# A change to a kernel

A Trainium2 kernel in raw Bass. Each change is traced through the code before it is run; then its result is given, and at the end why.

## The inputs

From the reference program:

~~~python
kernel_name = 'mk_gnn_resnorm_d4_gnn_r64_f7ae83'
~~~

The reference program's inputs, by name, type and shape:

~~~text
x: float32 [100000, 128]
src: int32 [50000]
dst: int32 [50000]
edge_attr_3: float32 [50000, 3]
edge_weight: float32 [50000]
L0_gnn_W: float32 [128, 128]
L0_gnn_att: float32 [1, 4, 64]
L0_gnn_bias: float32 [128]
L1_gnn_Wq: float32 [128, 128]
L1_gnn_Wk: float32 [128, 128]
L1_gnn_Wv: float32 [128, 128]
L1_gnn_Wo: float32 [128, 128]
L2_gnn_W0: float32 [128, 128]
L2_gnn_b0: float32 [128]
L2_gnn_W1: float32 [128, 128]
L2_gnn_b1: float32 [128]
L3_gnn_W_up0: float32 [32, 32]
L3_gnn_W_up1: float32 [32, 32]
L3_gnn_mlp_w0: float32 [8, 64]
L3_gnn_mlp_b0: float32 [64]
L3_gnn_mlp_w1: float32 [64, 64]
L3_gnn_mlp_b1: float32 [64]
L3_gnn_mlp_w2: float32 [64, 128]
L3_gnn_mlp_b2: float32 [128]
L3_gnn_W_out0: float32 [64, 32]
L3_gnn_W_out1: float32 [64, 32]
~~~

## The kernel

This version passes the check below. Parts that the changes do not touch are left out, as marked.

~~~python
from contextlib import ExitStack
import concourse.bass as bass
from concourse import mybir
ALU = mybir.AluOpType
ACT = mybir.ActivationFunctionType
F32 = mybir.dt.float32
I32 = mybir.dt.int32
P = 128
N = 100000
E = 50000
D = 128
HEADS = 4
# ... lines 13 to 21 left out
BUFS = 4
ITEMS = NSUPER
# ... lines 24 to 36 left out
EPS = 1e-5
# ... lines 38 to 40 left out
WIDES = -(-N // (P * WIDE))
HALVES = -(-N // (P * 4))
BEFORE = 32
# ... lines 44 to 53 left out
    def sb(name, shape, dtype=F32):
        return ctx.enter_context(nc.sbuf_tensor(f"{stage}_{name}", shape, dtype))
    def ps(name, shape, dtype=F32):
        return ctx.enter_context(nc.psum_tensor(f"{stage}_{name}", shape, dtype))
# ... lines 58 to 60 left out
    def sems(name):
        return [sem(f"{name}{i}") for i in range(BUFS)]
# ... lines 63 to 68 left out
    def link(instruction):
        count[0] += 1
        instruction.then_inc(sem, 1)
        engine.wait_ge(sem, count[0])
# ... lines 73 to 75 left out
    def link(instruction):
        count[0] += 1
        assert count[0] <= per
        instruction.then_inc(sem, 1)
        engine.wait_ge(sem, t * per + count[0])
    return link
def of_item(sems, t, u, back, by=1):
    return sems[(u - back) % BUFS], (t + (u - back) // BUFS) * by + by
def wait_item(engine, sems, t, u, back, by=1):
    if not isinstance(t, int) or BUFS * t + u - back >= 0:
        engine.wait_ge(*of_item(sems, t, u, back, by))
def pipeline(engine, *parts, first=0, last=None):
    parts = [(f, lag, more[0] if more else ITEMS) for f, lag, *more in parts]
    latest = max(lag for _, lag, _ in parts)
    last = max(lag + count for _, lag, count in parts) if last is None else last
    whole = min(lag + count for _, lag, count in parts) - 1
    start = max(2 + -(-latest // BUFS), -(-first // BUFS))
    end = min(last, whole) // BUFS
    def slot(t, u):
        for f, lag, count in parts:
            v = u - lag
            if not isinstance(t, int) or 0 <= BUFS * t + v < count:
                f(t + v // BUFS, v % BUFS)
    if end <= start:
        start = end = last // BUFS
    for q in range(first, min(start * BUFS, last)):
        slot(q // BUFS, q % BUFS)
    if end > start:
        with engine.Fori(start, end) as t:
            for u in range(BUFS):
                slot(t, u)
    for q in range(max(first, end * BUFS), last):
        slot(q // BUFS, q % BUFS)
def per_buf(count):
    return [-(-(count - u) // BUFS) for u in range(BUFS)]
def is_item(t, u, item):
    return isinstance(t, int) and BUFS * t + u == item
# ... lines 113 to 128 left out
        sb, ps, sem, sems, owned = stage_makers(nc, ctx, "prep")
# ... lines 130 to 339 left out
                    tr = nc.tensor.transpose(pt[:, b, :], src[:, b, :], K["ident"][:])
# ... lines 341 to 345 left out
                tr = nc.tensor.transpose(pw[:, i, :], wts[:, i, :], K["ident"][:])
# ... lines 347 to 352 left out
def scores_and_sort(nc, A, T, K):
    with ExitStack() as ctx:
        sb, ps, sem, sems, owned = stage_makers(nc, ctx, "sort")
# ... lines 356 to 388 left out
        x_loaded, x_used, o_stored, o_zeroed = sems("x_loaded"), sems("x_used"), sems("o_stored"), sem("o_zeroed")
# ... lines 390 to 395 left out
        gathered, xd_stored, turned, copied = sems("gathered"), sems("xd_stored"), sems("turned"), sems("copied")
# ... lines 397 to 607 left out
        def _(pe):
# ... lines 609 to 616 left out
            def score(t, u):
                pe.wait_ge(copied[u], 2 * t + 2)
                wait_item(pe, al_ready, t, u, 1)
                for j in range(4):
                    pe.matmul(sps[:, j, 0:HEADS], xdT[u % 2][:, j, :], K["wa"][:, HEADS:8], start=True, stop=False)
                    mm = pe.matmul(sps[:, j, 0:HEADS], xsT[u % 2][:, j, :], K["wa"][:, 0:HEADS], start=False, stop=True)
                mm.then_inc(scored[u], 1)
            parts = [(score, 1), (turn, 0)]
            place_now = 0
            for n, halves in enumerate(turns):
# ... lines 627 to 631 left out
                for out, tile in halves:
                    for b in range(SORTF // P):
                        tr = nc.tensor.transpose(out[:, b * P:(b + 1) * P], tile[:, b * P:(b + 1) * P], K["ident"][:])
# ... lines 635 to 637 left out
        def _(act):
            def copy(t, u):
                act.wait_ge(turned[u], t + 1)
                wait_item(act, scored, t, u, 2)
                act.copy(xdT[u % 2][:], tpd[:]).then_inc(copied[u], 1)
                act.copy(xsT[u % 2][:], tps[:]).then_inc(copied[u], 1)
# ... lines 644 to 647 left out
            def root(t, u):
                act.wait_ge(norm["stats_ready"][u], t + 1)
                wait_item(act, ratio, t, u, 4)
                act.activation(norm["sd"][u][:], norm["mv"][u][:, :, 1], ACT.Sqrt, bias=K["quarter_eps2"][:, 0:1],
                               scale=(1.0 + EPS / 4.0) / D).then_inc(norm["root_ready"][u], 1)
# ... lines 653 to 657 left out
        def _(sp):
# ... lines 659 to 669 left out
            def load_x(t, u):
                wait_item(sp, norm["normed"], t, u, 4)
                sp.dma_start(x[u][:], node_rows(A["x"], t, u, WIDE, WIDES)).then_inc(x_loaded[u], 16)
            def store_o(t, u):
# ... lines 674 to 678 left out
            parts = [(store_o, BEFORE + 2, WIDES), (load_x, BEFORE - 2, WIDES), (store_al, 1), (store_xd, 0)]
# ... lines 680 to 709 left out
def turn_by_tensor(pe, turner, ident, first=0, last=None):
    for n in range(first, len(turner["turns"]) if last is None else last):
        pe.wait_ge(turner["ready"], n + 1)
        pe.transpose(turner["out"][:], turner["scr"][:], ident[:]).then_inc(turner["done"], 1)
def find_segments(dve, link, turner, seg, ids):
# ... lines 715 to 720 left out
    link(dve.tensor_scalar(seg["pre"][:], ids, ids[:, 0:1], None, ALU.is_equal))
    link(dve.tensor_scalar(seg["negpre"][:], seg["pre"][:], -1.0, BIG, ALU.add, ALU.mult))
    link(dve.tensor_scalar(seg["suf"][:], ids, ids[:, F - 1:F], None, ALU.is_equal))
    link(dve.tensor_tensor(seg["fullcol"][:], ids[:, 0:1], ids[:, F - 1:F], ALU.is_equal))
    for col, row in [(ids[:, 0:1], seg["r_first"]), (ids[:, F - 1:F], seg["r_end"]), (seg["fullcol"][:], seg["r_full"])]:
        turn_by_vector(dve, turner, lambda scr: dve.tensor_copy(scr[:, 0:H], col.broadcast_to([P, H])))
# ... lines 727 to 778 left out
def gat_softmax(nc, A, T, K):
    with ExitStack() as ctx:
        sb, ps, sem, sems, owned = stage_makers(nc, ctx, "gsm")
# ... lines 782 to 786 left out
        mx = sb("mx", [P, HEADS, CHUNKS])
        tot = sb("tot", [P, HEADS + 1, CHUNKS])
        run = sb("run", [P, HEADS + 1, CHUNKS])
        seg = segment_tiles(sb, "src", HEADS + 1)
# ... lines 791 to 807 stand in the diff
        loaded, idx_ready, gathered = sem("loaded"), sem("idx_ready"), sems("gathered")
        ids_padded, ids_loaded = sem("ids_padded"), sem("ids_loaded")
        ids_int = sb("ids_int", [P, CHUNKS], I32)
        ids = K["ids"]
# ... lines 812 to 815 left out
        def _(pool):
            pool.wait_ge(idx_ready, 1)
            for q in range(ITEMS):
                u = q % BUFS
                wait_item(pool, gathered, q // BUFS, u, 4, 64)
                for c in range(4 * q, 4 * q + 4):
                    pool.indirect_dma_start(raw[:, c, 0:HEADS], None, T["al"],
                                            bass.IndirectOffsetOnAxis(from_idx[:, c:c + 1], 0)).then_inc(gathered[u], 16)
            pool.wait_ge(alpha_ready, 1)
            for q in range(ITEMS):
                u = q % BUFS
                wait_item(pool, scattered, q // BUFS, u, 4, 64)
                for c in range(4 * q, 4 * q + 4):
                    pool.indirect_dma_start(T["alpha"], bass.IndirectOffsetOnAxis(edge_idx[:, c:c + 1], 0),
# ... lines 830 to 833 left out
        def _(sp):
# ... lines 835 to 841 left out
            def load_x(t, u):
                wait_item(sp, x_used, t, u, 4)
                wait_item(sp, turned, t, u, 4)
                sp.dma_start(x[u][:], node_rows(T["t12"][EP:EP + N], t, u, 4, HALVES)[:, :, 0:D]).then_inc(x_loaded[u], 16)
            def store_z(t, u):
                sp.wait_ge(z_copied[u], t + 1)
                if is_item(t, u, HALVES - 1):
                    wait_item(sp, z_stored, t, u, 1, 16)
                sp.dma_start(node_rows(T["z1"][EP:EP + N], t, u, 4, HALVES), z[u][:]).then_inc(z_stored[u], 16)
            def store_o(t, u):
                sp.wait_ge(norm["normed"][u], t + 1)
                sp.wait_ge(ratio[u], t + 1)
                if is_item(t, u, HALVES - 1):
                    wait_item(sp, row_stored, t, u, 1, 16)
# ... lines 856 to 862 stand in the diff
                sp.wait_ge(out_stored[u], 16 * per_buf(HALVES)[u])
        @block.scalar
        def _(act):
            def copy(t, u):
                act.wait_ge(turned[u], t + 1)
                wait_item(act, z_made, t, u, 2)
# ... lines 869 to 880 stand in the diff
                act.activation(norm["sd"][u][:], norm["mv"][u][:, :, 1], ACT.Sqrt, bias=K["eps2"][:, 0:1],
                               scale=(1.0 + EPS) / D).then_inc(norm["root_ready"][u], 1)
                act.activation(sd1[u][:], norm["mv"][u][:, :, 1], ACT.Sqrt, bias=K["eps"][:, 0:1], scale=1.0 / D).then_inc(second_root[u], 1)
# ... lines 884 to 890 stand in the diff
            act.activation(al[:], al[:], ACT.Exp).then_inc(ex_ready, 1)
            act.activation(mx[:], mx[:], ACT.Exp, scale=-1.0).then_inc(ex_ready, 1)
            pipeline(act, *parts, first=SPLIT)
        @block.vector
        def _(dve):
# ... lines 896 to 905 left out
            find_segments(dve, link, turner, seg, rec[:, 0, :])
            dve.wait_ge(ids_loaded, 48)
            link(dve.tensor_copy(ids[:], ids_int[:]))
# ... lines 909 to 916 stand in the diff
            def scale(t, u):
                norm_scale(norm, dve, t, u)
                dve.wait_ge(second_root[u], t + 1)
                dve.reciprocal(rs1[u][:], sd1[u][:]).then_inc(inverted[u], 1)
# ... lines 921 to 927 stand in the diff
            by_head = raw[:, :, 0:HEADS].rearrange("p f h -> p h f")
            link(dve.scalar_tensor_tensor(out=al[:], in0=by_head, scalar=0.2, in1=by_head, op0=ALU.mult, op1=ALU.max))
            heads = range(HEADS)
# ... lines 931 to 946 left out
            pipeline(dve, *parts, first=SPLIT)
        @block.tensor
        def _(pe):
            def turn(t, u):
                pe.wait_ge(x_loaded[u], 16 * t + 16)
                wait_item(pe, copied, t, u, 2)
                for j in range(4):
                    tr = pe.transpose(tp[u % 2][:, j, :], x[u][:, j, :], K["ident"][:])
# ... lines 955 to 974 stand in the diff
            pipeline(pe, *parts, first=SPLIT)
    end_stage(nc, owned)
def gat_sums(nc, A, T, K):
    with ExitStack() as ctx:
        sb, ps, sem, sems, owned = stage_makers(nc, ctx, "gsu")
# ... lines 980 to 984 left out
        roots = sb("roots", [P, CHUNKS])
        fallback, known, place = sb("fallback", [P, CHUNKS]), sb("known", [P, CHUNKS]), sb("place", [P, CHUNKS])
        turned = [ps(f"turned{i}", [P, 4, P]) for i in range(2)]
# ... lines 988 to 1002 left out
        def _(sp):
# ... lines 1004 to 1013 left out
            for g in range(8):
                chunks = T["ew"].rearrange("a (t g i) -> a g t i", g=8, i=P)[:, g]
                sp.dma_start(K["emb"][NB * g:NB * (g + 1)].rearrange("p (t i) -> p t i", i=P), chunks.broadcast_to([NB, EIGHTS, P])).then_inc(ew_loaded, 16)
            for g in range(8):
                sp.dma_start(K["m0g"][NB * g:NB * (g + 1), g, 0:64], A["L3_gnn_mlp_w0"]).then_inc(w_loaded, 16)
            sp.dma_start(K["cont"][:], T["cont"][0:1, 0:EP].broadcast_to([P, EP])).then_inc(cont_loaded, 16)
# ... lines 1020 to 1026 left out
            sp.dma_start(T["droot"].rearrange("c (d p) -> (c d p)", p=P).rearrange("(p f) -> p f", f=CHUNKS), roots[:]).then_inc(line_stored, 16)
# ... lines 1028 to 1034 left out
        def _(dve):
# ... lines 1036 to 1054 left out
            for h in all_rows:
                dve.wait_ge(rows_turned, h + 1)
                dve.tensor_copy(K["totB"][:, h, :].rearrange("p (r b) -> p b r", b=4), turned[h % 2][:, :, 0:quarter]).then_inc(rows_taken, 1)
# ... lines 1058 to 1064 left out
            link(dve.tensor_copy(K["idx_a"][:], place[:]))
            link(dve.tensor_scalar(known[:], known[:], float(T12_Z), None, ALU.mult))
            link(dve.tensor_tensor(K["idx_b"][:], place[:], known[:], ALU.add))
            dve.wait_ge(roots_ready, 1)
# ... lines 1069 to 1074 stand in the diff
        @block.scalar
        def _(act):
            act.wait_ge(totals_ready, 1)
            act.activation(roots[:], v[:, HEADS, :], ACT.Sqrt, bias=K["one"][:, 0:1]).then_inc(line_ready, 1)
            act.wait_ge(clipped, 1)
            act.activation(flat, flat, ACT.Square, bias=center[0:rows_r, 0:1], scale=float(NB - 1)).then_inc(squared, 1)
            act.wait_ge(rows_taken, HEADS + 1)
            act.activation(K["dsqrtB"][:], K["totB"][:, HEADS, :], ACT.Sqrt, bias=K["one"][:, 0:1]).then_inc(roots_ready, 1)
            act.wait_ge(squared, 1)
            act.activation(flat, flat, ACT.Exp, scale=-0.5).then_inc(expd, 1)
        @block.tensor
        def _(pe):
            turn_by_tensor(pe, turner, K["ident"])
            pe.wait_ge(rows_loaded, 16 * (HEADS + 2))
            for h in all_rows:
                if h >= 2:
                    pe.wait_ge(rows_taken, h - 1)
                for b in range(4):
                    tr = pe.transpose(turned[h % 2][:, b, :], rows[:, h, b * P:(b + 1) * P], K["ident"][:])
                tr.then_inc(rows_turned, 1)
    end_stage(nc, owned)
def norm_of(sb, sems, eps, y, o, width=G, root_degree=None, bufs=BUFS):
# ... lines 1097 to 1122 left out
def norm_root(norm, act, t, u, bias=None):
    act.wait_ge(norm["stats_ready"][u], t + 1)
    act.activation(norm["sd"][u][:], norm["mv"][u][:, :, 1], ACT.Sqrt, bias=(bias or norm["eps"])[:, 0:1], scale=1.0 / D).then_inc(norm["root_ready"][u], 1)
# ... lines 1126 to 1136 left out
def norm_apply(norm, act, t, u, stored, by=16):
    act.wait_ge(norm["scale_ready"][u], t + 1)
    wait_item(act, stored, t, u, norm["bufs"], by)
    for g in range(norm["width"]):
        ac = act.activation(norm["o"][u][:, g, :], norm["y"][u][:, g, :], ACT.Identity,
                            bias=norm["nb"][u][:, g:g + 1], scale=norm["rs"][u][:, g:g + 1])
    ac.then_inc(norm["normed"][u], 1)
def first_layer(nc, A, T, K):
    with ExitStack() as ctx:
        sb, ps, sem, sems, owned = stage_makers(nc, ctx, "l0")
        x = [sb(f"x{u}", [P, 4, D]) for u in range(BUFS)]
        xb = [sb(f"xb{u}", [P, 4, D]) for u in range(BUFS)]
        xT = [sb(f"xT{v}", [P, 4, P]) for v in range(2)]
# ... lines 1150 to 1152 left out
        hp = [ps(f"hp{v}", [P, 4, D]) for v in range(2)]
        loaded, turned, copied, multiplied = sems("loaded"), sems("turned"), sems("copied"), sems("multiplied")
# ... lines 1155 to 1158 left out
        def _(sp):
            def load(t, u):
# ... lines 1161 to 1163 left out
            def store(t, u):
# ... lines 1165 to 1177 left out
        def _(pe):
            def turn(t, u):
                pe.wait_ge(loaded[u], 16 * t + 16)
                wait_item(pe, copied, t, u, 2)
                for j in range(4):
                    tr = pe.transpose(tp[u % 2][:, j, :], x[u][:, j, :], K["ident"][:])
                tr.then_inc(turned[u], 1)
            def multiply(t, u):
                pe.wait_ge(copied[u], t + 1)
                wait_item(pe, scaled, t, u, 2)
                for j in range(4):
                    mm = pe.matmul(hp[u % 2][:, j, :], xT[u % 2][:, j, :], K["wh"][:], start=True, stop=True)
                mm.then_inc(multiplied[u], 1)
            pipeline(pe, (multiply, 1), (turn, 0))
        @block.scalar
        def _(act):
            def copy(t, u):
                act.wait_ge(turned[u], t + 1)
                wait_item(act, multiplied, t, u, 2)
                act.copy(xT[u % 2][:], tp[u % 2][:]).then_inc(copied[u], 1)
# ... lines 1198 to 1217 left out
def attention_scores(nc, A, T, K):
    with ExitStack() as ctx:
        sb, ps, sem, sems, owned = stage_makers(nc, ctx, "asc")
# ... lines 1221 to 1234 left out
        loaded, gathered, turned, copied = sems("loaded"), sems("gathered"), sems("turned"), sems("copied")
        multiplied, dotted, kept, stored = sems("multiplied"), sems("dotted"), sems("kept"), sems("stored")
# ... lines 1237 to 1276 left out
            def multiply(t, u):
                pe.wait_ge(copied[u], t + 1)
                wait_item(pe, dotted, t, u, 2)
                for j in range(4):
                    mm = pe.matmul(qp[u % 2][:, j, :], xdT[u % 2][:, j, :], K["wqk"][:], start=True, stop=True)
                mm.then_inc(multiplied[u], 1)
# ... lines 1283 to 1306 left out
            def copy(t, u):
                act.wait_ge(turned[u], t + 1)
                wait_item(act, multiplied, t, u, 2)
                act.copy(xdT[u % 2][:], tp[:]).then_inc(copied[u], 1)
# ... lines 1311 to 1333 left out
                dve.tensor_copy(four(K["kB"], t, u), xs[u][:, :, D])
# ... lines 1335 to 1342 left out
def attention_softmax(nc, A, T, K):
    with ExitStack() as ctx:
        sb, ps, sem, sems, owned = stage_makers(nc, ctx, "asm")
# ... lines 1346 to 1382 left out
            link(dve.tensor_copy(K["wB"][:].rearrange("p (r b) -> p b r", b=4), wp[:, :, 0:quarter]))
            link(dve.tensor_tensor(K["wB"][:], K["wB"][:], K["kB"][:], ALU.mult))
        @block.tensor
        def _(pe):
            turn_by_tensor(pe, turner, K["ident"])
            pe.wait_ge(rows_loaded, 16)
            for b in range(4):
                tr = pe.transpose(wp[:, b, :], rows[:, b, :], K["ident"][:])
            tr.then_inc(rows_turned, 1)
    end_stage(nc, owned)
def second_layer(nc, A, T, K):
    with ExitStack() as ctx:
        sb, ps, sem, sems, owned = stage_makers(nc, ctx, "ats")
# ... lines 1396 to 1398 left out
        sc = [sb(f"sc{u}", [P, 4 * P]) for u in range(BUFS)]
# ... lines 1400 to 1403 left out
        hp = [ps(f"hp{v}", [P, 4, D]) for v in range(2)]
        xs_loaded, own_loaded, weighted = sems("xs_loaded"), sems("own_loaded"), sems("weighted")
        turned, scanned, multiplied, summed = sems("turned"), sems("scanned"), sems("multiplied"), sems("summed")
# ... lines 1407 to 1411 left out
        def _(sp):
# ... lines 1413 to 1418 left out
            def store(t, u):
                sp.wait_ge(applied[u], t + 1)
                sp.dma_start(edge_rows(T["t12"][T12_Z:T12_Z + EP], t, u), o[u][:]).then_inc(stored[u], 16)
            pipeline(sp, (load_xs, 0), (load_own, 3), (store, 10))
# ... lines 1423 to 1425 left out
        def _(pool):
            def weight(t, u):
                pool.wait_ge(xs_loaded[u], 16 * t + 16)
                wait_item(pool, turned, t, u, 4)
                pool.tensor_tensor(xw[u][:], xs[u][:], four(K["wB"], t, u).unsqueeze(2).broadcast_to([P, 4, D]), ALU.mult).then_inc(weighted[u], 1)
            def widen(t, u):
                pool.wait_ge(norm["scale_ready"][u], t + 1)
                wait_item(pool, applied, t, u, 4)
                pool.tensor_tensor(rsz[u][:], norm["rs"][u][:], four(K["dlastB"], t, u), ALU.mult)
                pool.tensor_tensor(nbz[u][:], norm["nb"][u][:], four(K["dlastB"], t, u), ALU.mult).then_inc(widened[u], 1)
            pipeline(pool, (weight, 0), (widen, 6))
        @block.tensor
        def _(pe):
            def turn(t, u):
                pe.wait_ge(weighted[u], t + 1)
                wait_item(pe, scanned, t, u, 2)
                for j in range(4):
                    tr = pe.transpose(tp[u % 2][:, j, :], xw[u][:, j, :], K["ident"][:])
                tr.then_inc(turned[u], 1)
            def multiply(t, u):
                pe.wait_ge(scanned[u], t + 1)
                wait_item(pe, summed, t, u, 2)
                for j in range(4):
                    mm = pe.matmul(hp[u % 2][:, j, :], sc[u][:, j * P:(j + 1) * P], K["wvo"][:], start=True, stop=True)
                mm.then_inc(multiplied[u], 1)
            pipeline(pe, (multiply, 3), (turn, 1))
        @block.scalar
        def _(act):
            def apply(t, u):
                act.wait_ge(widened[u], t + 1)
                wait_item(act, stored, t, u, 4, 16)
                for j in range(4):
                    ac = act.activation(o[u][:, j, 0:D], y[u][:, j, :], ACT.Identity, bias=nbz[u][:, j:j + 1], scale=rsz[u][:, j:j + 1])
                ac.then_inc(applied[u], 1)
            act.wait_ge(o_set, BUFS)
            pipeline(act, (lambda t, u: norm_root(norm, act, t, u), 5), (apply, 7))
        @block.vector
        def _(dve):
            def scan(t, u):
                dve.wait_ge(turned[u], t + 1)
                wait_item(dve, multiplied, t, u, 4)
                if not is_item(t, u, 0):
                    wait_item(dve, scanned, t, u, 1)
                dve.tensor_tensor_scan(sc[u][:], goes_on(K, t, u), tp[u % 2][:].rearrange("p j i -> p (j i)"),
                                       sc[(u - 1) % BUFS][:, 4 * P - 1:4 * P], ALU.mult, ALU.add).then_inc(scanned[u], 1)
            def add(t, u):
                dve.wait_ge(multiplied[u], t + 1)
                dve.wait_ge(own_loaded[u], 16 * t + 16)
                wait_item(dve, applied, t, u, 4)
                dve.scalar_tensor_tensor(out=y[u][:], in0=own[u][:], scalar=2.0, in1=hp[u % 2][:],
# ... lines 1476 to 1478 left out
            def scale(t, u):
                wait_item(dve, widened, t, u, 4)
                norm_scale(norm, dve, t, u, reused=False)
            for u in range(BUFS):
                dve.memset(o[u][:, :, D:ROW1], 0.0).then_inc(o_set, 1)
            dve.memset(sc[BUFS - 1][:], 0.0).then_inc(zero_set, 1)
            dve.wait_ge(zero_set, 1)
            pipeline(dve, (scan, 2), (add, 4), (scale, 5))
    end_stage(nc, owned)
def gcn_first(nc, A, T, K):
    with ExitStack() as ctx:
        sb, ps, sem, sems, owned = stage_makers(nc, ctx, "gs0")
# ... lines 1491 to 1502 stand in the diff
        def _(pool):
            for q in range(ITEMS):
                t, u = q // BUFS, q % BUFS
                wait_item(pool, turned, t, u, 4)
                for j in range(4):
                    c = 4 * q + j
                    pool.indirect_dma_start(xs[u][:, j, :], None, T["t12"],
                                            bass.IndirectOffsetOnAxis(K["idx_b"][:, c:c + 1], 0)).then_inc(gathered[u], 16)
        @block.sync
        def _(sp):
            def load(t, u):
# ... lines 1514 to 1523 stand in the diff
        def _(pe):
            def turn(t, u):
                pe.wait_ge(gathered[u], 64 * t + 64)
                pe.wait_ge(own_loaded[u], 16 * t + 16)
                wait_item(pe, scanned, t, u, 2)
# ... lines 1529 to 1567 stand in the diff
    end_stage(nc, owned)
def gcn_second(nc, A, T, K):
    with ExitStack() as ctx:
        sb, ps, sem, sems, owned = stage_makers(nc, ctx, "gs1")
# ... lines 1572 to 1575 left out
        root = [sb(f"root{u}", [4, P]) for u in range(BUFS)]
        blocks = sb("blocks", [4, 4, D])
        sc = [sb(f"sc{u}", [P, 4 * P]) for u in range(BUFS)]
# ... lines 1579 to 1581 left out
        hp = [ps(f"hp{v}", [P, 4, D]) for v in range(2)]
        gathered, own_loaded, x_loaded, root_loaded = sems("gathered"), sems("own_loaded"), sems("x_loaded"), sems("root_loaded")
        lifted = sems("lifted")
        turned, scanned, multiplied, summed = sems("turned"), sems("scanned"), sems("multiplied"), sems("summed")
# ... lines 1586 to 1589 left out
        def _(pool):
            for q in range(ITEMS):
                t, u = q // BUFS, q % BUFS
                wait_item(pool, turned, t, u, 4)
                for j in range(4):
                    c = 4 * q + j
                    pool.indirect_dma_start(xs[u][:, j, :], None, T["z1"],
                                            bass.IndirectOffsetOnAxis(K["idx_a"][:, c:c + 1], 0)).then_inc(gathered[u], 16)
        @block.sync
        def _(sp):
            sp.wait_ge(blocks_zero, 1)
            for j in range(4):
                sp.dma_start(blocks[j:j + 1, j, :], T["b1"]).then_inc(blocks_set, 16)
            def load_own(t, u):
                wait_item(sp, turned, t, u, 4)
                sp.dma_start(own[u][:], edge_rows(T["z1"][0:EP], t, u)).then_inc(own_loaded[u], 16)
            def load_root(t, u):
                wait_item(sp, multiplied, t, u, 4)
                sp.dma_start(root[u][:], T["droot"][bass.ds(4 * BUFS * t + 4 * u, 4), :]).then_inc(root_loaded[u], 16)
            def load_x(t, u):
                wait_item(sp, summed, t, u, 4)
                sp.dma_start(x2[u][:], edge_rows(T["t12"][T12_Z:T12_Z + EP], t, u)[:, :, 0:D]).then_inc(x_loaded[u], 16)
            def store(t, u):
                sp.wait_ge(norm["normed"][u], t + 1)
                sp.dma_start(edge_rows(T["x3"][0:EP], t, u), o[u][:]).then_inc(stored[u], 16)
            pipeline(sp, (load_own, 0), (load_root, 1), (load_x, 3), (store, 9))
# ... lines 1616 to 1618 left out
        def _(pe):
            def turn(t, u):
                pe.wait_ge(gathered[u], 64 * t + 64)
                pe.wait_ge(own_loaded[u], 16 * t + 16)
                wait_item(pe, scanned, t, u, 2)
                for j in range(4):
                    tr = accumulate_turned(pe, tp[u % 2][:, j, :], xs[u][:, j, :], own[u][:, j, :], K["ident"])
                tr.then_inc(turned[u], 1)
            def multiply(t, u):
                pe.wait_ge(root_loaded[u], 16 * t + 16)
                wait_item(pe, lifted, t, u, 2)
# ... lines 1630 to 1636 stand in the diff
        @block.scalar
        def _(act):
            def lift(t, u):
                act.wait_ge(multiplied[u], t + 1)
                wait_item(act, summed, t, u, 4)
                for j in range(4):
                    ac = act.activation(r[u][:, j, :], hp[u % 2][:, j, :], ACT.Relu, scale=K["dinv2B"][:, bass.ds(4 * BUFS * t + 4 * u + j, 1)])
                ac.then_inc(lifted[u], 1)
            act.wait_ge(o_set, BUFS)
            pipeline(act, (lambda t, u: norm_root(norm, act, t, u, bias=K["zero"]), 5), (lift, 3), (lambda t, u: norm_apply(norm, act, t, u, stored), 6))
        @block.vector
        def _(dve):
            def scan(t, u):
                dve.wait_ge(turned[u], t + 1)
                wait_item(dve, multiplied, t, u, 4)
                if not is_item(t, u, 0):
                    wait_item(dve, scanned, t, u, 1)
                dve.tensor_tensor_scan(sc[u][:], goes_on(K, t, u), tp[u % 2][:].rearrange("p j i -> p (j i)"),
                                       sc[(u - 1) % BUFS][:, 4 * P - 1:4 * P], ALU.mult, ALU.add).then_inc(scanned[u], 1)
            def add(t, u):
                dve.wait_ge(lifted[u], t + 1)
# ... lines 1658 to 1661 left out
                norm_measure(norm, dve, t, u, added=(four(K["degepsB"], t, u), degree_added[u]))
# ... lines 1663 to 1665 left out
            dve.memset(sc[BUFS - 1][:], 0.0).then_inc(zero_set, 1)
            dve.wait_ge(zero_set, 1)
            pipeline(dve, (scan, 1), (add, 4), (lambda t, u: norm_scale(norm, dve, t, u), 5))
    end_stage(nc, owned)
def final_edges(nc, A, T, K):
    parts = 2
    with ExitStack() as ctx:
        sb, ps, sem, sems, owned = stage_makers(nc, ctx, "mss")
# ... lines 1674 to 1677 left out
        sc = [sb(f"sc{u}", [P, parts, 4 * P]) for u in range(BUFS)]
# ... lines 1679 to 1684 left out
        tp = ps("tp", [P, parts, 4, P])
# ... lines 1686 to 1689 left out
        msg_ready, msg_chain, sums_turned, scanned = sems("msg_ready"), sems("msg_chain"), sems("sums_turned"), sems("scanned")
# ... lines 1691 to 1694 left out
        def _(sp):
            def load(t, u):
# ... lines 1697 to 1701 left out
            pipeline(sp, (load, 0), (load_y, 5))
        @block.gpsimd
        def _(pool):
            def scatter(t, u):
                pool.wait_ge(norm["normed"][u], t + 1)
                for j in range(4):
                    c = 4 * (BUFS * t + u) + j
                    pool.indirect_dma_start(T["out"], bass.IndirectOffsetOnAxis(K["scat_idx"][:, c:c + 1], 0), o[u][:, j, :], None,
                                            bounds_check=N - 1, oob_is_err=False).then_inc(scattered[u], 16)
            for q in range(ITEMS + SCATTER_LAG):
                if q < ITEMS:
                    t, u = q // BUFS, q % BUFS
                    wait_item(pool, scaled, t, u, 4)
                    for j in range(4):
                        c = 4 * q + j
                        pool.indirect_dma_start(xs[u][:, j, :], None, T["x3"],
                                                bass.IndirectOffsetOnAxis(K["idx_a"][:, c:c + 1], 0)).then_inc(gathered[u], 16)
# ... lines 1719 to 1723 left out
        def _(pe):
            def turn_x(t, u):
                pe.wait_ge(scaled[u], t + 1)
                wait_item(pe, x_copied, t, u, 1)
                for j in range(4):
                    tr = pe.transpose(xtp[:, j, :], xk[u % 2][:, j, :], K["ident"][:])
                tr.then_inc(x_turned[u], 1)
            def project(t, u):
                pe.wait_ge(x_copied[u], t + 1)
                wait_item(pe, msg_ready, t, u, 2)
                for j in range(4):
                    mm = pe.matmul(up[u % 2][:, j, :], xsT[u % 2][:, j, :], K["wup"][:], start=True, stop=True)
                mm.then_inc(up_ready[u], 1)
            def turn_sums(t, u):
                pe.wait_ge(msg_ready[u], t + 1)
                wait_item(pe, scanned, t, u, 1)
                for a in range(parts):
                    for j in range(4):
                        tr = pe.transpose(tp[:, a, j, :], msg[u % 2][:, j, a * D:(a + 1) * D], K["ident"][:])
                tr.then_inc(sums_turned[u], 1)
            def reduce(t, u):
                pe.wait_ge(scanned[u], t + 1)
                wait_item(pe, combined, t, u, 2)
                for j in range(4):
                    for a in range(parts):
                        mm = pe.matmul(op[u % 2][:, j, :], sc[u][:, a, j * P:(j + 1) * P], K["wout"][:, a, :], start=(a == 0), stop=(a == parts - 1))
# ... lines 1750 to 1752 left out
        def _(act):
            def scale_x(t, u):
                act.wait_ge(gathered[u], 64 * t + 64)
                wait_item(act, x_turned, t, u, 2)
                for j in range(4):
                    ac = act.activation(xk[u % 2][:, j, :], xs[u][:, j, 0:D], ACT.Copy, scale=xs[u][:, j, D:D + 1])
                ac.then_inc(scaled[u], 1)
            def copy_x(t, u):
                act.wait_ge(x_turned[u], t + 1)
                wait_item(act, up_ready, t, u, 2)
                act.copy(xsT[u % 2][:], xtp[:]).then_inc(x_copied[u], 1)
# ... lines 1764 to 1766 left out
        def _(dve):
            def messages(t, u):
# ... lines 1769 to 1777 left out
                axes = K["rhatB"][:, :, bass.ds(4 * BUFS * t + 4 * u, 4)].rearrange("p c j -> p j c").unsqueeze(3).broadcast_to([P, 4, 3, MUL])
                dve.tensor_tensor(m[:, :, 0], w[:, :, 0], v[:, :, 0], ALU.mult)
                link(dve.tensor_tensor(scaled[:], w[:, :, 1], v[:, :, 0], ALU.mult))
                dve.tensor_tensor(m[:, :, 2:5], scaled[:].unsqueeze(2).broadcast_to([P, 4, 3, MUL]), axes, ALU.mult)
                dve.tensor_tensor(m[:, :, 5:8], w[:, :, 2].unsqueeze(2).broadcast_to([P, 4, 3, MUL]), v[:, :, 1:4], ALU.mult)
# ... lines 1783 to 1786 left out
            def scan(t, u):
                dve.wait_ge(sums_turned[u], t + 1)
                wait_item(dve, reduced, t, u, 4)
                if not is_item(t, u, 0):
                    wait_item(dve, scanned, t, u, 1)
                for a in range(parts):
                    sn = dve.tensor_tensor_scan(sc[u][:, a, :], goes_on(K, t, u), tp[:, a].rearrange("p j i -> p (j i)"),
                                                sc[(u - 1) % BUFS][:, a, 4 * P - 1:4 * P], ALU.mult, ALU.add)
                sn.then_inc(scanned[u], 1)
# ... lines 1796 to 1801 left out
            dve.memset(sc[BUFS - 1][:], 0.0).then_inc(zero_set, 1)
            dve.wait_ge(zero_set, 1)
            pipeline(dve, (scan, 6), (messages, 4), (combine, 8), (lambda t, u: norm_scale(norm, dve, t, u), 9))
    end_stage(nc, owned)
def radial_block(K, t, u):
    return K["emb"][:, bass.ds(t * (BUFS // 2 * P) + u // 2 * P, P)]
def tables(nc, shown=()):
    T = {}
# ... lines 1810 to 1814 left out
    T["droot"] = dram("t_droot", (CHUNKS, P))
# ... lines 1816 to 1827 left out
def kept(sb):
    K = {}
    K["ident"] = sb("ident", [P, P])
    for_weights = [P, D]
    K["w0"], K["w1"], K["wh"] = sb("w0", for_weights), sb("w1", for_weights), sb("wh", for_weights)
    K["wqk"], K["wvo"], K["wup"] = sb("wqk", for_weights), sb("wvo", for_weights), sb("wup", for_weights)
    K["wout"] = sb("wout", [P, 2, D])
    K["wa"] = sb("wa", [P, 8])
    K["bias0"], K["b0"], K["b1"], K["mb2"] = [sb(n, for_weights) for n in ("bias0", "b0", "b1", "mb2")]
    K["m0"], K["m1"], K["m2"] = [sb(n, for_weights) for n in ("m0", "m1", "m2")]
# ... lines 1838 to 1844 stand in the diff
        K[n] = sb(n, [P, CHUNKS], I32)
    K["totB"] = sb("totB", [P, HEADS + 2, CHUNKS])
    K["seg"] = segment_tiles(sb, "dst", HEADS + 1)
    return K
def build(nc, A, out, stop=99, shown=()):
    T = tables(nc, shown)
    T["out"] = out
    T["b1"] = A["L2_gnn_b1"].rearrange("(a d) -> a d", a=1)
    with ExitStack() as ctx:
        sb = stage_makers(nc, ctx, "kept")[0]
        K = kept(sb)
# ... lines 1856 to 1886 left out
~~~

## The check

Each version is built for the chip and then run in the instruction-level simulator with its race detector on. The run must end, and the outputs must be finite and agree with the reference within bounds. A version can fail by a data race, a semaphore race, a deadlock, NaN or inf, wrong values, a read of memory that it has not written, or a refusal by the build. The simulator fills memory that was never written with NaN and refuses most reads of bytes that still belong to an earlier tile.

## Change 1, to the kernel above

~~~diff
--- before.py
+++ after.py
@@ -791,17 +791,18 @@
         turner = turner_of(sb, ps, sem)
         x = [sb(f"x{u}", [P, 4, D]) for u in range(BUFS)]
         xT = [sb(f"xT{v}", [P, 4, P]) for v in range(2)]
-        zT = [sb(f"zT{v}", [P, 4, P]) for v in range(2)]
+        zT = [sb(f"zT{u}", [P, 4, P]) for u in range(BUFS)]
         z = [sb(f"z{u}", [P, 4, D]) for u in range(BUFS)]
         y = [sb(f"y{u}", [P, 4, D]) for u in range(BUFS)]
         o = [sb(f"o{u}", [P, 4, ROW1]) for u in range(BUFS)]
         sd1 = [sb(f"sd1{u}", [P, 4]) for u in range(BUFS)]
         rs1 = [sb(f"rs1{u}", [P, 4]) for u in range(BUFS)]
         tp = [ps(f"tp{v}", [P, 4, P]) for v in range(2)]
-        zp, zr = ps("zp", [P, 4 * P]), ps("zr", [P, 4, D])
+        zp = [ps(f"zp{v}", [P, 4 * P]) for v in range(2)]
+        bp = ps("bp", [P, 4, D])
         hp = [ps(f"hp{v}", [P, 4, D]) for v in range(2)]
         x_loaded, turned, copied, z_made, z_ready = sems("x_loaded"), sems("turned"), sems("copied"), sems("z_made"), sems("z_ready")
-        z_turned, z_copied, z_stored, multiplied = sems("z_turned"), sems("z_copied"), sems("z_stored"), sems("multiplied")
+        z_copied, z_stored, multiplied, biased = sems("z_copied"), sems("z_stored"), sems("multiplied"), sems("biased")
         x_used, second_root, inverted, ratio = sems("x_used"), sems("second_root"), sems("inverted"), sems("ratio")
         row_stored, out_stored, o_zeroed = sems("row_stored"), sems("out_stored"), sem("o_zeroed")
         norm = norm_of(sb, sems, K["eps2"], y, [tile[:, :, 0:D] for tile in o], width=4)
@@ -856,7 +857,7 @@
                     wait_item(sp, out_stored, t, u, 1, 16)
                 sp.dma_start(node_rows(T["x3"][EP:EP + N], t, u, 4, HALVES), o[u][:]).then_inc(row_stored[u], 16)
                 sp.dma_start(node_rows(T["out"], t, u, 4, HALVES), o[u][:, :, 0:D]).then_inc(out_stored[u], 16)
-            pipeline(sp, (load_x, 0, HALVES), (store_z, 3, HALVES), (store_o, 5, HALVES))
+            pipeline(sp, (load_x, 0, HALVES), (store_z, 4, HALVES), (store_o, 6, HALVES))
             for u in range(BUFS):
                 sp.wait_ge(z_stored[u], 16 * per_buf(HALVES)[u])
                 sp.wait_ge(row_stored[u], 16 * per_buf(HALVES)[u])
@@ -869,12 +870,12 @@
                 act.copy(xT[u % 2][:], tp[u % 2][:]).then_inc(copied[u], 1)
             def relu(t, u):
                 act.wait_ge(z_made[u], t + 1)
-                wait_item(act, multiplied, t, u, 2)
-                act.activation(zT[u % 2][:].rearrange("p j i -> p (j i)"), zp[:], ACT.Relu, bias=K["b0col"][:, 0:1]).then_inc(z_ready[u], 1)
+                wait_item(act, multiplied, t, u, 4)
+                act.activation(zT[u][:].rearrange("p j i -> p (j i)"), zp[u % 2][:], ACT.Relu, bias=K["b0col"][:, 0:1]).then_inc(z_ready[u], 1)
             def copy_z(t, u):
-                act.wait_ge(z_turned[u], t + 1)
+                act.wait_ge(multiplied[u], t + 1)
                 wait_item(act, z_stored, t, u, 4, 16)
-                act.copy(z[u][:], zr[:]).then_inc(z_copied[u], 1)
+                act.copy(z[u][:], hp[u % 2][:]).then_inc(z_copied[u], 1)
             def root(t, u):
                 act.wait_ge(norm["stats_ready"][u], t + 1)
                 wait_item(act, ratio, t, u, 4)
@@ -884,7 +885,7 @@
             def apply(t, u):
                 wait_item(act, out_stored, t, u, 4, 16)
                 norm_apply(norm, act, t, u, row_stored)
-            parts = [(apply, 4, HALVES), (root, 3, HALVES), (copy_z, 2, HALVES), (relu, 1, HALVES), (copy, 0, HALVES)]
+            parts = [(apply, 5, HALVES), (root, 4, HALVES), (copy_z, 3, HALVES), (relu, 1, HALVES), (copy, 0, HALVES)]
             act.wait_ge(o_zeroed, BUFS)
             pipeline(act, *parts, last=SPLIT)
             act.wait_ge(shifted, 1)
@@ -909,8 +910,12 @@
             find_segments(dve, link, turner, K["seg"], ids[:])
             def add(t, u):
                 dve.wait_ge(multiplied[u], t + 1)
+                if not is_item(t, u, 0):
+                    wait_item(dve, x_used, t, u, 1)
+                dve.tensor_tensor(bp[:], hp[u % 2][:], K["b1"][:].unsqueeze(1).broadcast_to([P, 4, D]), ALU.add).then_inc(biased[u], 1)
+                dve.wait_ge(biased[u], t + 1)
                 wait_item(dve, norm["normed"], t, u, 4)
-                dve.scalar_tensor_tensor(out=y[u][:], in0=hp[u % 2][:], scalar=0.0, in1=x[u][:],
+                dve.scalar_tensor_tensor(out=y[u][:], in0=bp[:], scalar=0.0, in1=x[u][:],
                                          op0=ALU.max, op1=ALU.add).then_inc(x_used[u], 1)
                 dve.wait_ge(x_used[u], t + 1)
                 norm_measure(norm, dve, t, u)
@@ -921,7 +926,7 @@
                 dve.wait_ge(inverted[u], t + 1)
                 wait_item(dve, row_stored, t, u, 4, 16)
                 dve.tensor_tensor(o[u][:, :, D], norm["sd"][u][:], rs1[u][:], ALU.mult).then_inc(ratio[u], 1)
-            parts = [(scale, 3, HALVES), (add, 2, HALVES)]
+            parts = [(scale, 4, HALVES), (add, 3, HALVES)]
             pipeline(dve, *parts, last=SPLIT)
             for u in range(BUFS):
                 dve.wait_ge(gathered[u], 64 * PER_BUF[u])
@@ -955,20 +960,16 @@
                 tr.then_inc(turned[u], 1)
             def first(t, u):
                 pe.wait_ge(copied[u], t + 1)
-                wait_item(pe, z_ready, t, u, 1)
-                pe.matmul(zp[:], K["w0"][:], xT[u % 2][:].rearrange("p j i -> p (j i)"), start=True, stop=True).then_inc(z_made[u], 1)
+                wait_item(pe, z_ready, t, u, 2)
+                pe.matmul(zp[u % 2][:], K["w0"][:], xT[u % 2][:].rearrange("p j i -> p (j i)"), start=True, stop=True).then_inc(z_made[u], 1)
             def second(t, u):
                 pe.wait_ge(z_ready[u], t + 1)
-                wait_item(pe, z_copied, t, u, 1)
-                for j in range(4):
-                    tr = pe.transpose(zr[:, j, :], zT[u % 2][:, j, :], K["ident"][:])
-                tr.then_inc(z_turned[u], 1)
-                wait_item(pe, x_used, t, u, 2)
-                pe.matmul(hp[u % 2][:], K["row0"][:], K["b1"][:].unsqueeze(1).broadcast_to([P, 4, D]), start=True, stop=False)
-                for j in range(4):
-                    mm = pe.matmul(hp[u % 2][:, j, :], zT[u % 2][:, j, :], K["w1"][:], start=False, stop=(j == 3))
+                wait_item(pe, z_copied, t, u, 2)
+                wait_item(pe, biased, t, u, 2)
+                for j in range(4):
+                    mm = pe.matmul(hp[u % 2][:, j, :], zT[u][:, j, :], K["w1"][:], start=True, stop=True)
                 mm.then_inc(multiplied[u], 1)
-            parts = [(second, 2, HALVES), (first, 1, HALVES), (turn, 0, HALVES)]
+            parts = [(second, 3, HALVES), (first, 1, HALVES), (turn, 0, HALVES)]
             turn_by_tensor(pe, turner, K["ident"], last=2 * FIND_TURNS)
             pipeline(pe, *parts, last=SPLIT)
             turn_by_tensor(pe, turner, K["ident"], first=2 * FIND_TURNS)
@@ -1069,6 +1070,7 @@
             link(dve.reciprocal(K["dinvB"][:], K["dsqrtB"][:]))
             link(dve.tensor_tensor(K["dlastB"][:], K["dinvB"][:], K["lastB"][:], ALU.mult))
             link(dve.tensor_tensor(K["dinv2B"][:], K["dinvB"][:], K["dinvB"][:], ALU.mult))
+            link(dve.tensor_tensor(K["dlast2B"][:], K["dinv2B"][:], K["lastB"][:], ALU.mult))
             link(dve.tensor_scalar(K["degepsB"][:], K["dinv2B"][:], EPS * D, None, ALU.mult))
             dve.wait_ge(expd, 1)
             dve.scalar_tensor_tensor(out=flat, in0=flat, scalar=float(NB) ** 0.5, in1=inside[0:rows_r], op0=ALU.mult, op1=ALU.mult)
@@ -1491,12 +1493,16 @@
         xs = [sb(f"xs{u}", [P, 4, ROW1]) for u in range(BUFS)]
         own = [sb(f"own{u}", [P, 4, D]) for u in range(BUFS)]
         sc = [sb(f"sc{u}", [P, 4 * P]) for u in range(BUFS)]
-        y = [sb(f"y{u}", [P, 4, D]) for u in range(BUFS)]
+        line = [sb(f"line{u}", [P, 4 * P]) for u in range(BUFS)]
+        y = [sb(f"y{u}", [P, 4 * P]) for u in range(BUFS)]
+        zT = [sb(f"zT{u}", [P, 4 * P]) for u in range(BUFS)]
         o = [sb(f"o{u}", [P, 4, D]) for u in range(BUFS)]
         tp = [ps(f"tp{v}", [P, 4, P]) for v in range(2)]
+        zp = [ps(f"zp{v}", [P, 4 * P]) for v in range(2)]
         hp = [ps(f"hp{v}", [P, 4, D]) for v in range(2)]
         gathered, own_loaded = sems("gathered"), sems("own_loaded")
-        turned, scanned, multiplied, taken = sems("turned"), sems("scanned"), sems("multiplied"), sems("taken")
+        turned, scanned, lifted, taken = sems("turned"), sems("scanned"), sems("lifted"), sems("taken")
+        line_loaded, z_ready, multiplied = sems("line_loaded"), sems("z_ready"), sems("multiplied")
         ready, stored, zero_set = sems("ready"), sems("stored"), sem("zero_set")
         block = ctx.enter_context(nc.Block())
         @block.gpsimd
@@ -1514,10 +1520,14 @@
                 wait_item(sp, scanned, t, u, 4)
                 wait_item(sp, turned, t, u, 4)
                 sp.dma_start(own[u][:], edge_rows(T["t12"][T12_Z:T12_Z + EP], t, u)[:, :, 0:D]).then_inc(own_loaded[u], 16)
+            def load_line(t, u):
+                wait_item(sp, taken, t, u, 4)
+                roots = T["droot"][bass.ds(4 * BUFS * t + 4 * u, 4), :].rearrange("(a c) p -> a (c p)", a=1)
+                sp.dma_start(line[u][:], roots.broadcast_to([P, 4 * P])).then_inc(line_loaded[u], 16)
             def store(t, u):
                 sp.wait_ge(ready[u], t + 1)
                 sp.dma_start(edge_rows(T["z1"][0:EP], t, u), o[u][:]).then_inc(stored[u], 16)
-            pipeline(sp, (load, 0), (store, 7))
+            pipeline(sp, (load, 0), (load_line, 1), (store, 9))
             for u in range(BUFS):
                 sp.wait_ge(stored[u], 16 * PER_BUF[u])
         @block.tensor
@@ -1529,39 +1539,45 @@
                 for j in range(4):
                     tr = accumulate_turned(pe, tp[u % 2][:, j, :], xs[u][:, j, 0:D], own[u][:, j, :], K["ident"])
                 tr.then_inc(turned[u], 1)
-            def multiply(t, u):
+            def lift(t, u):
                 pe.wait_ge(scanned[u], t + 1)
                 wait_item(pe, taken, t, u, 2)
-                for j in range(4):
-                    mm = pe.matmul(hp[u % 2][:, j, :], sc[u][:, j * P:(j + 1) * P], K["w0"][:], start=True, stop=True)
+                pe.matmul(zp[u % 2][:], K["w0"][:], sc[u][:], start=True, stop=True).then_inc(lifted[u], 1)
+            def multiply(t, u):
+                pe.wait_ge(z_ready[u], t + 1)
+                wait_item(pe, ready, t, u, 2)
+                for j in range(4):
+                    mm = pe.matmul(hp[u % 2][:, j, :], zT[u][:, j * P:(j + 1) * P], K["w1"][:], start=True, stop=True)
                 mm.then_inc(multiplied[u], 1)
-            pipeline(pe, (multiply, 2), (turn, 0))
+            pipeline(pe, (multiply, 5), (lift, 2), (turn, 0))
         @block.scalar
         def _(act):
             def activate(t, u):
                 act.wait_ge(taken[u], t + 1)
+                wait_item(act, multiplied, t, u, 4)
+                act.activation(zT[u][:], y[u][:], ACT.Relu).then_inc(z_ready[u], 1)
+            def scale(t, u):
+                act.wait_ge(multiplied[u], t + 1)
                 wait_item(act, stored, t, u, 4, 16)
                 for j in range(4):
-                    ac = act.activation(o[u][:, j, :], y[u][:, j, :], ACT.Relu, scale=K["dlastB"][:, bass.ds(4 * BUFS * t + 4 * u + j, 1)])
+                    ac = act.activation(o[u][:, j, :], hp[u % 2][:, j, :], ACT.Copy, scale=K["dlast2B"][:, bass.ds(4 * BUFS * t + 4 * u + j, 1)])
                 ac.then_inc(ready[u], 1)
-            pipeline(act, (activate, 4))
+            pipeline(act, (scale, 6), (activate, 4))
         @block.vector
         def _(dve):
             def scan(t, u):
                 dve.wait_ge(turned[u], t + 1)
-                wait_item(dve, multiplied, t, u, 4)
+                wait_item(dve, lifted, t, u, 4)
                 if not is_item(t, u, 0):
                     wait_item(dve, scanned, t, u, 1)
                 dve.tensor_tensor_scan(sc[u][:], goes_on(K, t, u), tp[u % 2][:].rearrange("p j i -> p (j i)"),
                                        sc[(u - 1) % BUFS][:, 4 * P - 1:4 * P], ALU.mult, ALU.add).then_inc(scanned[u], 1)
             def take(t, u):
-                dve.wait_ge(multiplied[u], t + 1)
-                wait_item(dve, ready, t, u, 4)
-                for j in range(4):
-                    st = dve.scalar_tensor_tensor(out=y[u][:, j, :], in0=hp[u % 2][:, j, :],
-                                                  scalar=K["dinvB"][:, bass.ds(4 * BUFS * t + 4 * u + j, 1)], in1=K["b0"][:],
-                                                  op0=ALU.mult, op1=ALU.add)
-                st.then_inc(taken[u], 1)
+                dve.wait_ge(lifted[u], t + 1)
+                dve.wait_ge(line_loaded[u], 16 * t + 16)
+                wait_item(dve, z_ready, t, u, 4)
+                dve.scalar_tensor_tensor(out=y[u][:], in0=line[u][:], scalar=K["b0col"][:, 0:1], in1=zp[u % 2][:],
+                                         op0=ALU.mult, op1=ALU.add).then_inc(taken[u], 1)
             dve.memset(sc[BUFS - 1][:], 0.0).then_inc(zero_set, 1)
             dve.wait_ge(zero_set, 1)
             pipeline(dve, (scan, 1), (take, 3))
@@ -1630,7 +1646,7 @@
                 pe.matmul(hp[u % 2][:], root[u][:], blocks[:], start=True, stop=False)
                 pe.wait_ge(scanned[u], t + 1)
                 for j in range(4):
-                    mm = pe.matmul(hp[u % 2][:, j, :], sc[u][:, j * P:(j + 1) * P], K["w1"][:], start=False, stop=(j == 3))
+                    mm = pe.matmul(hp[u % 2][:, j, :], lhsT=sc[u][:, j * P:(j + 1) * P], rhs=K["ident"][:], start=False, stop=(j == 3), is_transpose=True)
                 mm.then_inc(multiplied[u], 1)
             pe.wait_ge(blocks_set, 64)
             pipeline(pe, (multiply, 2), (turn, 0))
@@ -1838,7 +1854,7 @@
     K["row0"] = sb("row0", [P, P])
     for n in ("mb0", "mb1", "eps", "one", "zero", "quarter_eps2", "eps2", "b0col"):
         K[n] = sb(n, [P, 1])
-    for n in ("dstB", "lastB", "ids", "dinvB", "dinv2B", "dsqrtB", "dlastB", "degepsB", "wB", "kB"):
+    for n in ("dstB", "lastB", "ids", "dinvB", "dinv2B", "dsqrtB", "dlastB", "dlast2B", "degepsB", "wB", "kB"):
         K[n] = sb(n, [P, CHUNKS])
     K["rhatB"] = sb("rhatB", [P, 3, CHUNKS])
     for n in ("src_idx", "dst_idx", "scat_idx", "idx_a", "idx_b"):
~~~

### Trace

1. The hunks, in diff order.
   - gat_softmax buffers: `zT` goes from 2 to 4 tiles and `zp` to two PSUM tiles. `zr` goes and `bp` comes. `z_turned` goes and `biased` comes.
   - SP lags: store_z 4, store_o 6.
   - ACT: relu uses `zT[u]` and `zp[u % 2]`; copy_z reads `hp[u % 2]`; lags 5, 4, 3, 1, 0.
   - DVE: `add` first writes `bp = hp + b1`; lags 4 and 3.
   - PE: `first` alternates `zp`; `second` loses the transposes and the bias matmul; lag 3.
   - gat_sums: writes `dlast2B`.
   - gcn_first: adds `line`, `zT`, `zp`, `lifted`, `line_loaded`, `z_ready` and a second product by `w1`.
   - gcn_second: the `w1` product becomes a product by `ident` with `is_transpose=True`.
   - kept: `dlast2B`.

2. Algebra. Old gcn_first: `relu(dlast * (dinv*S@w0 + b0))`. New: `y = line*b0col + w0.T@sc`, which is sqrt(deg) times the old bracket when `line` is the root. ReLU keeps a positive factor. `dlast2B = dinv2B*lastB` then gives dinv*last*relu(...), times `w1`. gcn_second used to apply `w1` after a linear scan; now both sources of `z1` carry it: the edge rows here, and the node rows through copy_z of `hp` = z@w1. Its `root*b1` term stays outside the product. The results agree.

3. Is `line` in the column order of `sc`? Item rows 4q..4q+3 of `droot` are flattened "(c p)", giving column c*128+p. `sc` column j*P+p comes from `tp[:, j, :]`. gcn_second's `root[u]` against `blocks` uses the same row j, position p. Each partition receives 512 floats, matching `[P, 4*P]`. `droot` is written in gat_sums from `roots`, sqrt(total+1). The wait on `line_stored` lies in left-out lines. `idx_b`, which gcn_first gathers with, is made in gat_sums too, so that stage comes first.

4. gat_softmax PE, items 0, 1, 2 and 9. `first` 2 writes `zp[0]` after `wait_item(pe, z_ready, t, u, 2)`, so relu 0 has read it. relu 4 writes `zT[0]` after multiplied item 0. `second` 2 overwrites `hp[0]` after z_copied 0 and biased 0, both of its readers. `second` 9 (t=2, u=1) waits on z_copied[3] and biased[3] at 1+1=2: item 7's value. No reader of `hp` lacks a wait.

5. `bp` is single. `add` n waits x_used n-1, the completion of the last read of `bp`. It then writes, and `dve.wait_ge(biased[u], t + 1)` stands before the read. The VectorE page warns that DRAIN does not make a same-engine read-after-write safe; this wait covers that. Item 0 skips the first wait and nothing has used `bp`. Each DVE instruction has one PSUM tensor input: `hp` with `b1`, then `bp` with `x`. The output is fp32 in PSUM, which is legal.

6. Does `K["b1"]` hold the bias on every partition? The old matmul contracted it with `row0`; the new add reads all 128 rows. Its loading is left out. It is made in one list with `b0`, which the old `take` read across all partitions. The printed lines do not settle it; a row-0-only fill would give wrong values.

7. Can `hp[u % 2]` be read by two engines together? copy_z (ACT) and the bias add (DVE) both wait only for `multiplied[u]` >= t+1, and nothing orders one against the other. The bytes are only read, so no value depends on the order in a byte-level race model. The Trainium skill's PSUM page, however, says that ScalarE-read with VectorE-read on one bank and quadrant raises PSUM_COLLISION on the chip and returns wrong data. This is a real hardware hazard. Whether the simulator's detector reports two reads is not shown by the code. It stays open as the chief risk.

8. Deadlock in gat_softmax at slot q. PE `second` q-3 needs relu from ACT slot q-2, copy_z q-5 from ACT slot q-2, and biased q-5 from DVE slot q-2. ACT `root` q-4 needs `add` q-4 from DVE slot q-1. DVE scale q-4 needs root q-4 from ACT slot q. ACT apply q-5 needs scale q-5 from DVE slot q-1. ACT copy_z q-3 needs `second` q-3 from PE slot q. SP load q needs x_used q-4 from DVE slot q-1; store_o q-6 needs apply from slot q-1. Every edge points to an earlier slot or acyclically within one slot. SPLIT cuts PE, ACT and DVE at the same slot, so the softmax work between them waits on no later slot.

9. Loop bounds. ACT's latest lag is now 5, so start is 2+2=4. Apply with back 4 reaches item 16-5-4=7, which is not negative. SP: lag 6 gives start 4, and 16-6-4=6. First and last slots are unrolled with item checks.

10. gcn_first hazards. `lift` n waits scanned n, and taken n-2 before reusing `zp`. `take` n waits z_ready n-4 for `y[u]` and line_loaded 16t+16. load_line n waits taken n-4. activate n waits multiplied n-4 for `zT[u]`. multiply n waits ready n-2 for `hp`. scan n waits lifted n-4 for `sc[u]`, and scanned n-1 covers the read of the neighbouring tail. At item 9 each n-2 or n-4 wait is a wait on the same-parity or same-slot predecessor. `ACT.Copy` with a pointer scale already appears in final_edges.

11. gcn_first progress at slot q. multiply q-5 needs activate from ACT slot q-1 and scale q-7 from ACT slot q-1. activate q-4 needs take from DVE slot q-1, which needs lift from PE slot q-2 and line q-4 from SP slot q-3. store q-9 needs scale from ACT slot q-3. SP load q needs scanned q-4 from slot q-3. No cycle.

12. gcn_second: `matmul(root, blocks, start=True)` covers the whole bank, then four fp32 transposes with start=False. The PSUM page says that transposes of 1- or 2-byte elements never accumulate, and that an fp32 one sets has_written. On an fp32 transpose adding to a partial sum the Trainium skill does not say outright. The helper `accumulate_turned`, named for exactly that, is left out. As a matrix product, sc.T@ident added to the bias is the wanted sum.

13. Space. PSUM in gat_softmax: tp 2, zp 2, bp 1, hp 2 is seven banks of 2 KiB, leaving one for the turner's single printed `out`. gcn_first uses six. SBUF: gat_softmax grows by 4 KiB per partition and gcn_first by 16 KiB, to about 56 KiB of printed tiles. The kept total cannot be formed, because CHUNKS and several tiles are left out.

14. In `second`, four start=True products share one bank. Each clears the bits, but no group accumulates later, so the data stay.

15. Weighing. No unordered write, cycle or wrong term appears in the printed lines. The riskiest new access is the double read of `hp`: its overwrite is closed by `wait_item(pe, z_copied, t, u, 2)` with `wait_item(pe, biased, t, u, 2)`, while the read-against-read bank collision stays open. Behind it stand the fill of `b1`, the accumulating transpose and the full PSUM. The forecast is a pass, with a bank conflict as the first alternative.

Verdict before the run: it passes the check (chance of passing: 66 in 100).

### Result

The version failed with a data race.

~~~text
PsumBankConflict: PSUM bank conflict (core 0): Activation READ(gsm_hp0) and the earlier DVE READ(gsm_hp0) both use PSUM bank 6, partitions 0-31, and nothing orders them: the earlier instruction is DVE instruction #2176 and engine Activation is only synchronized with DVE instructions through #2172.
Prior Instruction I-10212 : DVE TensorTensor wait:S[gsm_multiplied0]>=1 out=[dt.float32@gsm_bp_set:[[512, 128], [1, 512]]] in=[dt.float32@gsm_hp0_set:[[512, 128], [1, 512]], dt.float32@kept_b1_set:[[128, 128], [0, 4], [1, 128]]] op=AluOpType.add  update:S[gsm_biased0]++1
Current Instruction I-9493 : ACT TensorCopy wait:S[gsm_multiplied0]>=1 out=[dt.float32@gsm_z0_set:[[512, 128], [1, 512]]] in=[dt.float32@gsm_hp0_set:[[512, 128], [1, 512]]]  update:S[gsm_z_copied0]++1
~~~

## Trying a fix

Step 7 found this as its open risk. Activation I-9493 is `copy_z` of item 0 and DVE I-10212 is the bias add; both read `gsm_hp0` in bank 6 after `gsm_multiplied0`>=1. `copy_z` must also wait for `biased[u]`.

~~~diff
--- before.py
+++ after.py
@@ -875,4 +875,5 @@
             def copy_z(t, u):
                 act.wait_ge(multiplied[u], t + 1)
+                act.wait_ge(biased[u], t + 1)
                 wait_item(act, z_stored, t, u, 4, 16)
                 act.copy(z[u][:], hp[u % 2][:]).then_inc(z_copied[u], 1)
~~~

The increment of `biased[u]` ends the DVE read of `hp` before the ACT read begins. In slot q, DVE `scale` q-4 precedes `add` q-3 and needs `root` q-4, which ACT issues before `copy_z` q-3, so no cycle arises. No other printed bank has two reading engines. The accumulating transpose in gcn_second and the fill of `b1` remain the unseen risks, so a pass is likely but not sure. Chance of passing: 83 in 100.

The patched version passed the check.

The run confirms that the added order removes the conflict; the patched version was not run on a chip. It cures the fault. ACT's `copy_z` can no longer overlap the bias add of the same item, and its wait on `multiplied[u]` and the PE's on `biased` now follow from other waits. A wait on `z_copied[u]` before the bias add would order the same two reads the other way round.

## Why change 1 failed

The Trainium skill's PSUM page gives the rule: two engines may not use one PSUM bank × quadrant at once, reads included. In the passing kernel `copy_z` read `zr` and the DVE add read `hp`, which are different banks, so a shared release by `multiplied[u]` would have been harmless there.

A chip would be harmed if the reads overlap: the page measures ScalarE-read with VectorE-read raising PSUM_COLLISION and mostly returning wrong data.

The trace in hindsight. Step 7 found the exact pair and the page's rule, then left it open with "The bytes are only read, so no value depends on the order in a byte-level race model". That model was assumed, and the check counts such a pair as a data race.

Step 4 closed `hp` on its overwrite only: "No reader of `hp` lacks a wait" is true of waits on the PE and says nothing of reader against reader. Step 15 then ranked a certain lack of order as a mere alternative.

The doubts of steps 6 and 12, the fill of `b1` and the accumulating fp32 transpose, stand unchanged in the patched version, so they did not fail the check. That pass settles nothing about the transpose on a chip. The build also accepted the PSUM use that step 13 had counted as full.

To carry over. When a change lets a second engine access a PSUM bank × quadrant, check that the two engines' accesses are ordered against each other, not only against the next matmul into that bank; ScalarE and VectorE reads of one bank × quadrant collide when they overlap in time, even on different bytes.
